# A change to a kernel

A Trainium2 kernel in raw Bass. Each change is traced through the code before it is run; then its result is given, and at the end why.

## The inputs

From the reference program:

~~~python
kernel_name = 'mk_adaln_ffn_d2_seqx_r4_dd6d52'
~~~

The reference program's inputs, by name, type and shape:

~~~text
x: float32 [128, 64, 1024]
cond_128: float32 [128, 128]
fside_S_0: float32 [64]
L0_cond_W0: float32 [128, 128]
L0_cond_b0: float32 [128]
L0_cond_W1: float32 [128, 128]
L0_cond_b1: float32 [128]
L0_cond_W2: float32 [128, 8]
L0_cond_b2: float32 [8]
L0_cond_weight: float32 [8, 64, 64, 1]
L0_cond_bias_k: float32 [8, 64]
L0_ffn_A: float32 [1024, 128]
L0_ffn_B: float32 [1024, 128]
L0_ffn_bias: float32 [1024]
L1_cond_weight: float32 [64, 16, 9]
L1_cond_c_weight: float32 [64, 128]
L1_ffn_W_up: float32 [1024, 1024]
L1_ffn_gate_w: float32 [4, 1024]
L1_ffn_expert_bias: float32 [4]
L1_ffn_lora_A: float32 [4, 8, 1024]
L1_ffn_lora_B: float32 [4, 1024, 8]
~~~

## The kernel

This version passes the check below.

~~~python
import concourse.bass as bass
from concourse import mybir
from contextlib import ExitStack
NB = 128
C = 64
L = 1024
RK = 128
E = 4
R = 8
NG = 4
NS = 32
NT = 64
WC = 36 + L
CH = [(0, 292), (548, 512), (292, 256)]
OFF = [36, 0, 0]
SL = [(0, 2), (4, 8), (2, 4)]
XR = 6
YR = 3
def adaln_ffn(nc, xT, xP, mlp, wkx, Bd, Ad, biasP, ccT, fsX, Td, Wd, Ld, ebias, out):
    fp32 = mybir.dt.float32
    f32r = mybir.dt.float32r
    ALU = mybir.AluOpType
    ACT = mybir.ActivationFunctionType
    AX = mybir.AxisListType
    agbD = nc.dram_tensor("agb_scratch", (NB, C), fp32, kind="Internal").ap()
    aggD = nc.dram_tensor("agg_scratch", (NB, C, C), fp32, kind="Internal").ap()
    ctx = ExitStack()
    with ctx:
        place = {"": (nc.sbuf_base + 31) // 32 * 32}
        def sb(name, shape, dt=fp32):
            size = 4
            for n in shape[1:]:
                size *= n
            place[name] = place[""]
            place[""] += (size + 31) // 32 * 32
            assert place[""] <= nc.sbuf_usable_end, (name, place[""], nc.sbuf_usable_end)
            return nc.alloc_sbuf_tensor_at(name, shape, dt, offset=place[name])
        def over(name, base, shape, start=0, dt=fp32):
            return nc.alloc_sbuf_tensor_at(name, shape, dt, offset=place[base] + 4 * start)
        Wh = sb("Wh", [128, 8, WC], f32r)
        Wl = sb("Wl", [128, 8, WC], f32r)
        Wr = over("Wr", "Wl", [128, 8, WC])
        Ah = sb("Ah", [128, 8, 128], f32r)
        Al = sb("Al", [128, 8, 128], f32r)
        Ar = over("Ar", "Al", [128, 8, 128])
        Bh = sb("Bh", [128, 8, RK], f32r)
        Bl = sb("Bl", [128, 8, RK], f32r)
        Br = over("Br", "Bl", [128, 8, RK])
        Th = sb("Th", [128, NG, 3, 128], f32r)
        Tl = sb("Tl", [128, NG, 3, 128], f32r)
        Tr = over("Tr", "Tl", [128, NG, 3, 128])
        Ls = sb("Ls", [99, L], f32r)
        biasb = sb("biasb", [128, L])
        ident = sb("ident", [128, 128])
        agg = sb("agg", [128, 2, 128])
        cbn = sb("cbn", [128, NS, 2])
        cb3 = sb("cb3", [128, NT, 3])
        gsB = sb("gsB", [128, 36])
        csB = sb("csB", [128, 1])
        fsB = sb("fsB", [128, 2])
        ebb = sb("ebb", [128, E])
        wts = sb("wts", [128, E])
        low = sb("low", [128, 2])
        xTh = sb("xTh", [128, 8, 256], f32r)
        xTl = sb("xTl", [128, 8, 256], f32r)
        xTr = over("xTr", "xTl", [128, 8, 256])
        u = sb("u", [128, 256])
        agb = sb("agb", [128, 256])
        v = over("v", "u", [128, 256])
        vh = sb("vh", [128, 2, 2, 4, 16], f32r)
        vl = sb("vl", [128, 2, 2, 4, 16], f32r)
        x1 = sb("x1", [128, XR, 8, 129])
        Xr = sb("Xr", [128, 8, 129])
        Xl = sb("Xl", [128, 2, 3, 8, 64], f32r)
        Xd = over("Xd", "Xl", [128, 2, 3, 8, 64])
        Xh = sb("Xh", [128, 2, 3, 8, 64], f32r)
        yh = sb("yh", [128, YR, 8, 128], f32r)
        yl = sb("yl", [128, YR, 8, 128], f32r)
        yr = over("yr", "yl", [128, YR, 8, 128])
        osb = sb("osb", [128, 8, 128])
        zl = sb("zl", [128, E + E * R])
        lg = sb("lg", [128, E])
        mx = sb("mx", [128, 1])
        sc = sb("sc", [128, E])
        m2 = sb("m2", [128, 1])
        zm = sb("zm", [128, E * R])
        zs = sb("zs", [128, 99])
        zst = sb("zst", [99, 128], f32r)
        O = [ctx.enter_context(nc.psum_tensor(f"O{i}", [128, 512], fp32)) for i in range(3)]
        F = [ctx.enter_context(nc.psum_tensor(f"F{i}", [128, 512], fp32)) for i in range(5)]
        small = over("small", "Xh", [128, 1024])
        pack = small[:, 0:402]
        condT = pack[:, 0:128]
        W0s = pack[:, 128:256]
        W1s = pack[:, 256:384]
        W2s = pack[:, 384:392]
        b2s = pack[:, 392:400]
        b0s = pack[:, 400:401]
        b1s = pack[:, 401:402]
        h1 = small[:, 416:544]
        h2 = small[:, 544:672]
        att = small[:, 672:680]
        atn = small[:, 680:688]
        nmx = small[:, 688:689]
        ssum = small[:, 689:690]
        rs = small[:, 690:691]
        ccs = small[:, 704:768]
        agbs = small[:, 768:832]
        ats = over("ats", "Xh", [128, 24], 1024)
        atsT = over("atsT", "Xh", [24, 128], 1056, f32r)
        wkr = over("wkr", "yh", [24, C * C + C])
        wks = over("wks", "yh", [24, C * C + C], 0, f32r)
        wkh = over("wkh", "Wh", [24, C * C + C], 4 * WC, f32r)
        stage = over("stage", "x1", [128, C * C], 2 * 8 * 129)
        ccX = over("ccX", "yl", [128, 2, 4, 2, 4, 16], 1088)
        onesr = over("onesr", "yl", [128, 128], 2112, f32r)
        Lr = over("Lr", "Xh", [96, L], 1536)
        Xr2 = over("Xr2", "yl", [128, 8, 129], 2240)
        def sem(name):
            return ctx.enter_context(nc.semaphore(name))
        g_con, g_wk, g_cc = (sem(n) for n in ("g_con", "g_wk", "g_cc"))
        d_mlp, d_wk, d_b, d_a, d_bi, d_cc, d_fs, d_t, d_l, d_eb = (
            sem(n) for n in ("d_mlp", "d_wk", "d_b", "d_a", "d_bi", "d_cc", "d_fs", "d_t", "d_l", "d_eb"))
        d_w = [sem(f"d_w{k}") for k in range(8)]
        d_z, d_abw, d_gw, d_ag, d_gg, d_st = (
            sem(n) for n in ("d_z", "d_abw", "d_gw", "d_ag", "d_gg", "d_st"))
        d_x = [sem(f"d_x{j}") for j in range(XR)]
        d_rx = [sem(f"d_rx{q}") for q in range(2)]
        p_mlp, p_ag, p_agb, p_b, p_cb, p_ws = (sem(n) for n in ("p_mlp", "p_ag", "p_agb", "p_b", "p_cb", "p_ws"))
        p_u, p_tu, p_v, p_o, p_p, p_c, p_cc, p_zt, p_dl = (sem(n) for n in ("p_u", "p_tu", "p_v", "p_o", "p_p", "p_c", "p_cc", "p_zt", "p_dl"))
        a_mlp, a_wk, a_b, a_ag, a_a, a_t, a_l, a_w, a_ws = (sem(n) for n in ("a_mlp", "a_wk", "a_b", "a_ag", "a_a", "a_t", "a_l", "a_w", "a_ws"))
        a_txh, a_u, a_tu, a_vh, a_xs, a_bi, a_pc, a_yh, a_zt = (sem(n) for n in ("a_txh", "a_u", "a_tu", "a_vh", "a_xs", "a_bi", "a_pc", "a_yh", "a_zt"))
        v_mlp, v_wk, v_ag, v_agb, v_b, v_cs, v_a, v_t, v_cb, v_l, v_w, v_ws = (
            sem(n) for n in ("v_mlp", "v_wk", "v_ag", "v_agb", "v_b", "v_cs", "v_a", "v_t", "v_cb", "v_l", "v_w", "v_ws"))
        v_txl, v_v, v_vl, v_x1, v_d, v_xs, v_ty, v_yl, v_z, v_f = (sem(n) for n in ("v_txl", "v_v", "v_vl", "v_x1", "v_d", "v_xs", "v_ty", "v_yl", "v_z", "v_f"))
        AGB = (O[0], O[1], O[2], F[0], F[1], F[2], F[3], O[0])
        def wkc(j):
            return slice(1024 * j, 1024 * j + (1024 if j < 3 else 1088))
        def pbank(s, g):
            return O[1] if s == 0 and g % 2 == 1 else F[4]
        def raw(s, q):
            return Xr2 if s == 0 and q == 1 else Xr
        def x1_half(s, i):
            o = x1[:, (2 * s + i // 2) % XR]
            return o[:, 0:4, 1:129] if i % 2 == 0 else o[:, 4:8, 0:128]
        block = ctx.enter_context(nc.Block())
        @block.sync
        def _(sp):
            def load_xT(s):
                if s >= NS:
                    return
                if s > 0:
                    sp.wait_ge(p_u, s)
                sp.dma_start(xTr[:, :, :], xT[s]).then_inc(d_z, 16)
            def load_x(t):
                if t >= NT:
                    return
                if t >= XR:
                    sp.wait_ge(v_f, 3 * (t - XR) + 3)
                sp.dma_start(x1[:, t % XR], xP[t]).then_inc(d_x[t % XR], 16)
            def load_agb(s):
                if s >= NS:
                    return
                sp.wait_ge(v_v, s)
                src = agbD[4 * s:4 * s + 4, :].rearrange("(a b) o -> a (b o)", a=1).broadcast_to([128, 256])
                sp.dma_start(agb[:, :], src).then_inc(d_ag, 16)
            def load_agg(s):
                if s >= NS:
                    return
                sp.wait_ge(p_v, s)
                if s == 1:
                    sp.wait_ge(d_gw, 16)
                for h in range(2):
                    src = aggD[4 * s + h:4 * s + 4:2, :, :].rearrange("t i o -> i t o")
                    sp.dma_start(agg[64 * h:64 * h + 64, :, 64 * h:64 * h + 64], src).then_inc(d_gg, 16)
            def rx(s, q):
                if s >= NS:
                    return
                sp.wait_ge(v_x1, 4 * s + 2 * q + 2)
                if s > 0:
                    sp.wait_ge(v_xs, 2 * s + q)
                for g in range(2):
                    for b in range(4):
                        p0 = 64 * g + 16 * b
                        sp.dma_start(raw(s, q)[:, 4 * g + b, :], x1[p0:p0 + 16, (2 * s + q) % XR, :, :]).then_inc(d_rx[q], 16)
            def store(t):
                sp.wait_ge(v_f, 3 * t + 3)
                sp.dma_start(out[t], osb[:, :, :]).then_inc(d_st, 16)
            sp.dma_start(pack, mlp).then_inc(d_mlp, 16)
            sp.dma_start(wkr[:, :], wkx).then_inc(d_wk, 16)
            load_xT(0)
            sp.dma_start(Br[:, :, :], Bd).then_inc(d_b, 16)
            sp.dma_start(ccs, ccT).then_inc(d_cc, 16)
            sp.dma_start(fsB[:, :], fsX).then_inc(d_fs, 16)
            sp.dma_start(ebb[:, :], ebias.rearrange("(a n) -> a n", a=1).broadcast_to([128, E])).then_inc(d_eb, 16)
            sp.dma_start(Ar[:, :, :], Ad).then_inc(d_a, 16)
            sp.dma_start(Tr[:, :, 0:2, :], Td).then_inc(d_t, 16)
            sp.dma_start(biasb[:, :], biasP.rearrange("(o n) -> o n", o=1).broadcast_to([128, L])).then_inc(d_bi, 16)
            load_x(0)
            load_x(1)
            for k in range(8):
                sp.dma_start(Wr[:, k, :], Wd[:, k, :]).then_inc(d_w[k], 16)
            sp.dma_start(Lr[:, :], Ld).then_inc(d_l, 16)
            load_xT(1)
            load_agb(1)
            rx(0, 0)
            sp.wait_ge(d_gw, 16)
            load_x(2)
            load_x(3)
            load_agg(1)
            load_xT(2)
            load_agg(2)
            load_agb(2)
            load_x(4)
            load_x(5)
            rx(1, 0)
            rx(1, 1)
            for it in range(NS):
                load_xT(it + 3)
                load_agg(it + 3)
                load_agb(it + 3)
                rx(it + 2, 0)
                store(2 * it)
                load_x(2 * it + 6)
                rx(it + 2, 1)
                store(2 * it + 1)
                load_x(2 * it + 7)
            sp.wait_ge(d_st, 16 * NT)
        @block.gpsimd
        def _(pool):
            pool.memset(ident[:, :], 0.0).then_inc(g_con, 1)
            pool.memset(low[:, :], 1.0).then_inc(g_con, 1)
            pool.wait_ge(g_con, 1)
            pool.affine_select(out=ident[:, :], in_=ident[:, :], compare_op=ALU.not_equal,
                               fill=1.0, base=0, pattern=[[-1, 128]], channel_multiplier=1).then_inc(g_con, 1)
            pool.wait_ge(g_con, 2)
            pool.affine_select(out=low[:, 0:1], in_=low[:, 0:1], compare_op=ALU.is_ge, fill=0.0, base=-16,
                               pattern=[[0, 1]], channel_multiplier=1).then_inc(g_con, 1)
            pool.affine_select(out=low[:, 1:2], in_=low[:, 1:2], compare_op=ALU.is_ge, fill=0.0, base=-98,
                               pattern=[[0, 1]], channel_multiplier=1).then_inc(g_con, 1)
            pool.memset(agg[:, :, :], 0.0).then_inc(g_con, 1)
            pool.wait_ge(d_wk, 16)
            pool.tensor_copy(wkh[:, wkc(0)], wkr[:, wkc(0)]).then_inc(g_wk, 1)
            pool.tensor_copy(wkh[:, wkc(1)], wkr[:, wkc(1)]).then_inc(g_wk, 1)
            pool.memset(onesr[:, :].bitcast(fp32), 1.0).then_inc(g_con, 1)
            for i in range(E):
                pool.memset(wts[:, i:i + 1], float(E - i)).then_inc(g_con, 1)
            pool.memset(ccX[:, :, :, :, :, :], 0.0).then_inc(g_cc, 1)
            pool.wait_ge(d_cc, 16)
            pool.wait_ge(g_cc, 1)
            for b in range(4):
                pool.tensor_copy(ccX[:, :, b, :, b, :], ccs.rearrange("p (q g n) -> p q g n", q=2, g=2)).then_inc(g_cc, 1)
        @block.scalar
        def _(act):
            def copy(dst, src):
                return act.activation(dst, src, ACT.Copy)
            def txh(s):
                if s >= NS:
                    return
                act.wait_ge(d_z, 16 * (s + 1))
                copy(xTh[:, :, :], xTr[:, :, :]).then_inc(a_txh, 1)
            def ut(s):
                if s >= NS:
                    return
                act.wait_ge(p_u, s + 1)
                if s > 0:
                    act.wait_ge(v_vl, s)
                copy(u[:, :], F[4][:, 0:256]).then_inc(a_u, 1)
            def tuu(s):
                if s >= NS:
                    return
                act.wait_ge(p_tu, s + 1)
                copy(u[:, :], F[4][:, 0:256]).then_inc(a_tu, 1)
            def vhi(s):
                if s >= NS:
                    return
                act.wait_ge(v_v, s + 1)
                copy(vh[:, :, :, :, :].rearrange("p q g b n -> p b (q g) n"),
                     v[:, :].rearrange("p (b g n) -> p b g n", b=4, g=4)).then_inc(a_vh, 1)
            def bias(s):
                if s >= NS:
                    return
                for i in range(4):
                    if s == 0 and i == 0:
                        act.wait_ge(d_bi, 16)
                    if s == 0:
                        act.wait_ge((v_ag, a_ag)[(3 + i) % 2 == 0], (3 + i) // 2 + 1)
                    if s == 1:
                        act.wait_ge(v_ty, i + 1)
                    if s == 2:
                        act.wait_ge(v_x1, 4 + i + 1)
                    if s > 2:
                        act.wait_ge(v_ty, 4 * (s - 2) + i + 1)
                    copy(F[i][:, :], biasb[:, 512 * (i % 2):512 * (i % 2) + 512]).then_inc(a_bi, 1)
            def xs(s, q):
                if s >= NS:
                    return
                act.wait_ge(v_d, 2 * s + q + 1)
                copy(Xh[:, q, 2], raw(s, q)[:, :, 1:128:2])
                copy(Xh[:, q, 0:2], Xd[:, q, 0:2]).then_inc(a_xs, 1)
            def pc(s, g):
                if s >= NS:
                    return
                act.wait_ge(p_p, 4 * s + g + 1)
                if s == 0:
                    act.wait_ge(v_x1, g + 1)
                elif s + 1 < NS:
                    act.wait_ge(v_x1, 4 * (s + 1) + g + 1)
                else:
                    act.wait_ge(v_ty, 4 * (s - 1) + g + 1)
                copy(F[g][:, :].rearrange("p (b e i) -> p b e i", b=4, e=2),
                     pbank(s, g)[:, 0:256].rearrange("p (b i) -> p b i", b=4).unsqueeze(2).broadcast_to([128, 4, 2, 64])).then_inc(a_pc, 1)
            def ys(s, q):
                if s >= NS:
                    return
                t = 2 * s + q
                act.wait_ge(v_ty, 4 * s + 2 * q + 2)
                copy(yh[:, t % YR], yr[:, t % YR]).then_inc(a_yh, 1)
            def zt(t):
                act.wait_ge(p_zt, t + 1)
                copy(zst[:, :], O[2][0:99, 0:128]).then_inc(a_zt, 1)
            def evac(c):
                act.wait_ge(p_ag, c + 1)
                copy(stage[:, 512 * c:512 * c + 512], AGB[c][:, :]).then_inc(a_ag, 1)
            def w(k):
                act.wait_ge(d_w[k], 16)
                copy(Wh[:, k, :], Wr[:, k, :]).then_inc(a_w, 1)
            act.wait_ge(p_mlp, 1)
            act.activation(h1, F[4][:, 0:128], ACT.Gelu, bias=b0s).then_inc(a_mlp, 1)
            act.wait_ge(p_mlp, 2)
            act.activation(h2, F[4][:, 128:256], ACT.Gelu, bias=b1s).then_inc(a_mlp, 1)
            act.wait_ge(v_mlp, 2)
            act.activation(atn, att, ACT.Exp, bias=nmx, accum_out=ssum).then_inc(a_mlp, 1)
            act.wait_ge(d_wk, 16)
            copy(wkh[:, wkc(2)], wkr[:, wkc(2)]).then_inc(a_wk, 1)
            copy(wkh[:, wkc(3)], wkr[:, wkc(3)]).then_inc(a_wk, 1)
            act.wait_ge(d_b, 16)
            copy(Bh[:, :, :], Br[:, :, :]).then_inc(a_b, 1)
            txh(0)
            evac(0)
            evac(2)
            evac(4)
            evac(6)
            act.wait_ge(v_ag, 4)
            act.wait_ge(a_ag, 4)
            act.wait_ge(g_con, 6)
            for b in range(4):
                h, t = b % 2, b // 2
                act.dma_start(agg[64 * h:64 * h + 64, t, 64 * h:64 * h + 64],
                              stage[b:b + 1, :].rearrange("p (i o) -> p i o", i=C)).then_inc(d_gg, 16)
            act.wait_ge(v_agb, 1)
            act.dma_start(agbD, agbs).then_inc(d_abw, 16)
            act.wait_ge(d_a, 16)
            copy(Ah[:, :, :], Ar[:, :, :]).then_inc(a_a, 1)
            w(0)
            act.wait_ge(d_abw, 16)
            act.dma_start(agb[:, :], agbD[0:4, :].rearrange("(a b) o -> a (b o)", a=1).broadcast_to([128, 256])).then_inc(d_ag, 16)
            act.dma_start(aggD.rearrange("n i o -> n (i o)"), stage[:, :]).then_inc(d_gw, 16)
            act.wait_ge(v_t, 1)
            copy(Th[:, :, :, :], Tr[:, :, :, :]).then_inc(a_t, 1)
            w(1)
            ut(0)
            tuu(0)
            bias(0)
            w(2)
            w(3)
            vhi(0)
            act.wait_ge(v_wk, 4)
            for k in range(4, 8):
                w(k)
            act.wait_ge(p_cb, 2)
            act.wait_ge(d_abw, 16)
            act.wait_ge(v_x1, 4)
            for g in range(2):
                for b in range(4):
                    p0 = 64 * g + 16 * b
                    act.dma_start(raw(0, 1)[:, 4 * g + b, :], x1[p0:p0 + 16, 1, :, :]).then_inc(d_rx[1], 16)
            act.wait_ge(d_l, 16)
            copy(Ls[0:96, :], Lr[:, :]).then_inc(a_l, 1)
            txh(1)
            xs(0, 0)
            act.wait_ge(v_l, 1)
            xs(0, 1)
            for c in range(3):
                act.wait_ge(p_ws, c + 1)
                copy(Ls[96:99, 128 * SL[c][0]:128 * SL[c][1]], O[c][96:99, OFF[c]:CH[c][1]]).then_inc(a_ws, 1)
            ut(1)
            tuu(1)
            vhi(1)
            pc(0, 0)
            pc(0, 1)
            pc(0, 2)
            ys(0, 0)
            pc(0, 3)
            ys(0, 1)
            bias(1)
            txh(2)
            xs(1, 0)
            bias(2)
            for it in range(NS):
                ut(it + 2)
                tuu(it + 2)
                vhi(it + 2)
                xs(it + 1, 1)
                zt(2 * it)
                txh(it + 3)
                pc(it + 1, 0)
                pc(it + 1, 1)
                pc(it + 1, 2)
                ys(it + 1, 0)
                pc(it + 1, 3)
                xs(it + 2, 0)
                ys(it + 1, 1)
                zt(2 * it + 1)
                bias(it + 3)
        @block.vector
        def _(dve):
            def txl(s, h):
                if s >= NS:
                    return
                dve.wait_ge(a_txh, s + 1)
                part = slice(4 * h, 4 * h + 4)
                dve.tensor_tensor(xTl[:, part, :], xTr[:, part, :], xTh[:, part, :].bitcast(fp32), ALU.subtract).then_inc(v_txl, 1)
            def vv(s):
                if s >= NS:
                    return
                dve.wait_ge(p_v, s + 1)
                dve.wait_ge(d_ag, 16 * (s + 1))
                if s == 0:
                    dve.wait_ge(v_cs, 1)
                else:
                    dve.wait_ge(v_vl, s)
                dve.scalar_tensor_tensor(out=v[:, :], in0=agb[:, :], scalar=csB[:, 0:1], in1=F[4][:, 0:256],
                                         op0=ALU.mult, op1=ALU.add).then_inc(v_v, 1)
            def vlo(s):
                if s >= NS:
                    return
                dve.wait_ge(a_vh, s + 1)
                dve.tensor_tensor(vl[:, :, :, :, :].rearrange("p q g b n -> p b (q g) n"),
                                  v[:, :].rearrange("p (b g n) -> p b g n", b=4, g=4),
                                  vh[:, :, :, :, :].bitcast(fp32).rearrange("p q g b n -> p b (q g) n"),
                                  ALU.subtract).then_inc(v_vl, 1)
            def addx(s, i):
                if s >= NS:
                    return
                if i % 2 == 0:
                    t = 2 * s + i // 2
                    dve.wait_ge(d_x[t % XR], 16 * (t // XR + 1))
                dve.wait_ge(p_o, 4 * s + i + 1)
                dst = x1_half(s, i)
                dve.tensor_tensor(dst, F[i][:, :].rearrange("p (c a) -> p c a", c=4), dst, ALU.add).then_inc(v_x1, 1)
            def xd(s, q):
                if s >= NS:
                    return
                dve.wait_ge(d_rx[q], 128 * (s + 1))
                if s > 0:
                    dve.wait_ge(p_c, 4 * (s - 1) + 2 * q + 2)
                x_ = raw(s, q)
                dve.tensor_tensor(Xd[:, q, 0], x_[:, :, 0:128:2], x_[:, :, 1:128:2], ALU.subtract)
                dve.tensor_tensor(Xd[:, q, 1], x_[:, :, 2:129:2], x_[:, :, 1:128:2], ALU.subtract).then_inc(v_d, 1)
            def xs(s, q):
                if s >= NS:
                    return
                dve.wait_ge(a_xs, 2 * s + q + 1)
                dve.tensor_tensor(Xl[:, q, 2], raw(s, q)[:, :, 1:128:2], Xh[:, q, 2].bitcast(fp32), ALU.subtract)
                dve.tensor_tensor(Xl[:, q, 0:2], Xd[:, q, 0:2], Xh[:, q, 0:2].bitcast(fp32), ALU.subtract).then_inc(v_xs, 1)
            def ty(s, g):
                if s >= NS:
                    return
                t = 2 * s + g // 2
                if g % 2 == 0 and t >= YR:
                    dve.wait_ge(p_cc, 3 * (t - YR) + 3)
                dve.wait_ge(p_c, 4 * s + g + 1)
                dve.transpose(yr[:, t % YR].rearrange("p (k r) (g b n) -> p g b k r n", r=2, g=2, b=4)[:, g % 2],
                              F[g][:, :].rearrange("p (b i) -> p b i", i=32)).then_inc(v_ty, 1)
            def ys(s, q):
                if s >= NS:
                    return
                t = 2 * s + q
                dve.wait_ge(a_yh, t + 1)
                dve.tensor_tensor(yl[:, t % YR], yr[:, t % YR], yh[:, t % YR].bitcast(fp32), ALU.subtract).then_inc(v_yl, 1)
            def zc(t):
                zz = zs[:, 0:96].rearrange("p (t n) -> p t n", t=3)
                dve.wait_ge(p_cc, 3 * t + 1)
                dve.scalar_tensor_tensor(out=zl[:, :], in0=gsB[:, :], scalar=cbn[:, t // 2, t % 2:t % 2 + 1], in1=O[0][:, 0:36],
                                         op0=ALU.mult, op1=ALU.add).then_inc(v_z, 1)
                if t > 0:
                    dve.wait_ge(p_zt, t)
                dve.tensor_copy(zs[:, 96:99].bitcast(f32r), cb3[:, t, :])
                dve.wait_ge(v_z, 8 * t + 1)
                dve.tensor_tensor(lg[:, :], zl[:, 0:4], ebb[:, :], ALU.add).then_inc(v_z, 1)
                dve.wait_ge(v_z, 8 * t + 2)
                dve.reduce_max(mx[:, :], lg[:, :], AX.X).then_inc(v_z, 1)
                dve.wait_ge(v_z, 8 * t + 3)
                dve.scalar_tensor_tensor(out=sc[:, :], in0=lg[:, :], scalar=mx[:, 0:1], in1=wts[:, :],
                                         op0=ALU.is_equal, op1=ALU.mult).then_inc(v_z, 1)
                dve.wait_ge(v_z, 8 * t + 4)
                dve.reduce_max(m2[:, :], sc[:, :], AX.X).then_inc(v_z, 1)
                dve.wait_ge(v_z, 8 * t + 5)
                dve.scalar_tensor_tensor(out=zm[:, :].rearrange("p (e r) -> p e r", e=E),
                                         in0=sc[:, :].unsqueeze(2).broadcast_to([128, E, R]), scalar=m2[:, 0:1],
                                         in1=zl[:, E:E + E * R].rearrange("p (e r) -> p e r", e=E),
                                         op0=ALU.is_equal, op1=ALU.mult).then_inc(v_z, 1)
                dve.wait_ge(v_z, 8 * t + 6)
                dve.tensor_copy(zz[:, 0::2, :].bitcast(f32r), zm[:, :].unsqueeze(1).broadcast_to([128, 2, 32])).then_inc(v_z, 1)
                dve.wait_ge(v_z, 8 * t + 7)
                dve.tensor_tensor(zz[:, 1, :].bitcast(f32r), zm[:, :], zz[:, 0, :], ALU.subtract).then_inc(v_z, 1)
            def f(t, c):
                lo, hi = SL[c]
                xs_ = x1[:, t % XR, lo:hi, 1:129] if c != 1 else x1[:, t % XR, lo:hi, 0:128]
                if c == 0 and t > 0:
                    dve.wait_ge(d_st, 16 * t)
                dve.wait_ge(p_dl, 3 * t + c + 1)
                dve.tensor_tensor(osb[:, lo:hi, :], O[c][:, OFF[c]:CH[c][1]].rearrange("p (c a) -> p c a", c=hi - lo), xs_,
                                  ALU.add).then_inc(v_f, 1)
            def evac(c):
                dve.wait_ge(p_ag, c + 1)
                dve.tensor_copy(stage[:, 512 * c:512 * c + 512], AGB[c][:, :]).then_inc(v_ag, 1)
            def w(k):
                dve.wait_ge(a_w, k + 1)
                dve.tensor_tensor(Wl[:, k, :], Wr[:, k, :], Wh[:, k, :].bitcast(fp32), ALU.subtract).then_inc(v_w, 1)
            dve.wait_ge(p_mlp, 3)
            dve.tensor_tensor(att, F[4][:, 384:392], b2s, ALU.add).then_inc(v_mlp, 1)
            dve.wait_ge(v_mlp, 1)
            dve.tensor_reduce(nmx, att, AX.X, ALU.max, negate=True).then_inc(v_mlp, 1)
            dve.wait_ge(a_mlp, 3)
            dve.reciprocal(rs, ssum).then_inc(v_mlp, 1)
            dve.wait_ge(v_mlp, 3)
            dve.tensor_scalar(att, atn, rs, None, ALU.mult).then_inc(v_mlp, 1)
            dve.wait_ge(v_mlp, 4)
            dve.tensor_copy(ats[:, 16:24].bitcast(f32r), att).then_inc(v_mlp, 1)
            dve.wait_ge(v_mlp, 5)
            dve.tensor_tensor(ats[:, 8:16].bitcast(f32r), ats[:, 16:24], att, ALU.subtract).then_inc(v_mlp, 1)
            dve.tensor_scalar(ats[:, 0:8].bitcast(f32r), ats[:, 16:24], -1.0, None, ALU.mult).then_inc(v_mlp, 1)
            dve.wait_ge(g_con, 5)
            for j in range(4):
                if j < 2:
                    dve.wait_ge(g_wk, j + 1)
                else:
                    dve.wait_ge(a_wk, j - 1)
                dve.scalar_tensor_tensor(out=wks[:, wkc(j)], in0=wkr[:, wkc(j)], scalar=low[0:24, 0:1], in1=wkh[:, wkc(j)].bitcast(fp32),
                                         op0=ALU.mult, op1=ALU.subtract).then_inc(v_wk, 1)
                if j == 0:
                    dve.wait_ge(p_mlp, 4)
                    dve.tensor_copy(atsT[:, :], O[0][0:24, 0:128]).then_inc(v_mlp, 1)
            evac(1)
            dve.wait_ge(a_b, 1)
            dve.tensor_tensor(Bl[:, :, :], Br[:, :, :], Bh[:, :, :].bitcast(fp32), ALU.subtract).then_inc(v_b, 1)
            evac(3)
            evac(5)
            evac(7)
            dve.wait_ge(p_agb, 1)
            dve.tensor_copy(agbs, F[4][:, 256:320]).then_inc(v_agb, 1)
            txl(0, 0)
            txl(0, 1)
            dve.wait_ge(a_a, 1)
            dve.tensor_tensor(Al[:, :, :], Ar[:, :, :], Ah[:, :, :].bitcast(fp32), ALU.subtract).then_inc(v_a, 1)
            dve.wait_ge(d_t, 16)
            dve.tensor_tensor(Tr[:, :, 2, :], Tr[:, :, 0, :], Tr[:, :, 1, :], ALU.add).then_inc(v_t, 1)
            dve.wait_ge(p_b, 1)
            dve.tensor_copy(csB[:, :], O[2][:, 64:65]).then_inc(v_cs, 1)
            w(0)
            dve.wait_ge(a_t, 1)
            dve.tensor_tensor(Tl[:, :, :, :], Tr[:, :, :, :], Th[:, :, :, :].bitcast(fp32), ALU.subtract).then_inc(v_t, 1)
            w(1)
            dve.wait_ge(d_fs, 16)
            dve.wait_ge(p_cb, 2)
            for q in range(2):
                dve.tensor_scalar(cbn[:, :, q], O[2][:, 32 * q:32 * q + 32], fsB[:, q:q + 1], None, ALU.add).then_inc(v_cb, 1)
            cbf = cbn[:, :, :].rearrange("p s q -> p (s q)")
            dve.wait_ge(v_cb, 2)
            dve.tensor_copy(cb3[:, :, 2].bitcast(f32r), cbf).then_inc(v_cb, 1)
            vv(0)
            w(2)
            vlo(0)
            w(3)
            addx(0, 0)
            addx(0, 1)
            addx(0, 2)
            addx(0, 3)
            for k in range(4, 8):
                w(k)
            dve.wait_ge(a_l, 1)
            dve.tensor_tensor(Ls[64:96, :], Lr[64:96, :], Ls[64:96, :].bitcast(fp32), ALU.subtract).then_inc(v_l, 1)
            xd(0, 0)
            xd(0, 1)
            xs(0, 0)
            xs(0, 1)
            txl(1, 0)
            txl(1, 1)
            dve.wait_ge(v_cb, 3)
            dve.tensor_tensor(cb3[:, :, 1].bitcast(f32r), cb3[:, :, 2], cbf, ALU.subtract).then_inc(v_cb, 1)
            dve.tensor_scalar(cb3[:, :, 0].bitcast(f32r), cb3[:, :, 2], -1.0, None, ALU.mult).then_inc(v_cb, 1)
            dve.wait_ge(a_ws, 1)
            dve.tensor_copy(gsB[:, :], O[0][:, 0:36]).then_inc(v_ws, 1)
            for c in range(3):
                lo, hi = 128 * SL[c][0], 128 * SL[c][1]
                dve.wait_ge(a_ws, c + 1)
                dve.scalar_tensor_tensor(out=Ls[96:99, lo:hi], in0=O[c][96:99, OFF[c]:CH[c][1]], scalar=low[96:99, 1:2],
                                         in1=Ls[96:99, lo:hi].bitcast(fp32), op0=ALU.mult, op1=ALU.subtract).then_inc(v_ws, 1)
            vv(1)
            vlo(1)
            ty(0, 0)
            ty(0, 1)
            ys(0, 0)
            ty(0, 2)
            ty(0, 3)
            ys(0, 1)
            for i in range(4):
                addx(1, i)
            xd(1, 0)
            txl(2, 0)
            txl(2, 1)
            xs(1, 0)
            dve.wait_ge(d_eb, 16)
            dve.wait_ge(v_cb, 5)
            for it in range(NS):
                t = 2 * it
                xd(it + 1, 1)
                zc(t)
                vv(it + 2)
                vlo(it + 2)
                xs(it + 1, 1)
                addx(it + 2, 0)
                addx(it + 2, 1)
                f(t, 0)
                addx(it + 2, 2)
                addx(it + 2, 3)
                f(t, 1)
                txl(it + 3, 0)
                ty(it + 1, 0)
                ty(it + 1, 1)
                txl(it + 3, 1)
                f(t, 2)
                xd(it + 2, 0)
                ys(it + 1, 0)
                ty(it + 1, 2)
                ty(it + 1, 3)
                zc(t + 1)
                xs(it + 2, 0)
                ys(it + 1, 1)
                f(t + 1, 0)
                f(t + 1, 1)
                f(t + 1, 2)
        @block.tensor
        def _(pe):
            def unit_u(s):
                if s >= NS:
                    return
                pe.wait_ge(v_txl, 2 * s + 2)
                if s == 0:
                    pe.wait_ge(v_b, 1)
                    pe.wait_ge(v_agb, 1)
                else:
                    pe.wait_ge(v_v, s)
                if s > 1:
                    pe.wait_ge(a_pc, 4 * (s - 1))
                for c in range(8):
                    pe.matmul(F[4][:, 0:256], Bh[:, c, :], xTh[:, c, :], start=c == 0, stop=False)
                    pe.matmul(F[4][:, 0:256], Bh[:, c, :], xTl[:, c, :], start=False, stop=False)
                    last = pe.matmul(F[4][:, 0:256], Bl[:, c, :], xTh[:, c, :], start=False, stop=c == 7)
                last.then_inc(p_u, 1)
            def unit_tu(s):
                if s >= NS:
                    return
                pe.wait_ge(a_u, s + 1)
                pe.transpose(F[4][:, 0:128], u[:, 0:128], ident[:, :])
                pe.transpose(F[4][:, 128:256], u[:, 128:256], ident[:, :]).then_inc(p_tu, 1)
            def unit_v(s):
                if s >= NS:
                    return
                pe.wait_ge(a_tu, s + 1)
                pe.wait_ge(d_gg, 32 * s + 64)
                pe.matmul(F[4][:, 0:128], u[:, 0:128], agg[:, 0, :], start=True, stop=True)
                pe.matmul(F[4][:, 128:256], u[:, 128:256], agg[:, 1, :], start=True, stop=True).then_inc(p_v, 1)
            def unit_o(s, i):
                if s >= NS:
                    return
                q, h = i // 2, i % 2
                if i == 0:
                    pe.wait_ge(v_vl, s + 1)
                if s == 0 and i == 0:
                    pe.wait_ge(v_a, 1)
                pe.wait_ge(a_bi, 4 * s + i + 1)
                for n_, (w, m) in enumerate(((vh, Ah), (vh, Al), (vl, Ah))):
                    last = pe.matmul(F[i][:, :], w[:, q].rearrange("p g b n -> p (g b n)"),
                                     m[:, 4 * h:4 * h + 4, :].rearrange("p c a -> p (c a)"), start=False, stop=n_ == 2,
                                     skip_group_check=True)
                last.then_inc(p_o, 1)
            def unit_p(s, g):
                if s >= NS:
                    return
                if g % 2 == 0:
                    pe.wait_ge(v_xs, 2 * s + g // 2 + 1)
                if s == 0 and g == 0:
                    pe.wait_ge(v_t, 2)
                if g == 0:
                    pe.wait_ge(v_v, min(s + 2, NS))
                elif s > 0:
                    pe.wait_ge(a_pc, 4 * s + g)
                elif g > 1:
                    pe.wait_ge(a_pc, g - 1)
                b0 = 4 * (g % 2)
                for n_, (w, m) in enumerate(((Th, Xh), (Tl, Xh), (Th, Xl))):
                    last = pe.matmul(pbank(s, g)[:, 0:256], w[:, g, 2, :], m[:, g // 2, 2, b0:b0 + 4, :].rearrange("p b i -> p (b i)"),
                                     start=n_ == 0, stop=n_ == 2)
                last.then_inc(p_p, 1)
            def unit_c(s, g):
                if s >= NS:
                    return
                pe.wait_ge(a_pc, 4 * s + g + 1)
                b0 = 4 * (g % 2)
                dst = F[g][:, :].rearrange("p (b e i) -> p e b i", b=4, e=2)
                for e in range(2):
                    for n_, (w, m) in enumerate(((Th, Xh), (Tl, Xh), (Th, Xl))):
                        last = pe.matmul(dst[:, e], w[:, g, e, :], m[:, g // 2, e, b0:b0 + 4, :],
                                         start=False, stop=n_ == 2, skip_group_check=True)
                last.then_inc(p_c, 1)
            def step_c(t, c, k):
                c0, w_ = CH[c]
                if c == 0 and k == 0:
                    pe.wait_ge(v_yl, t + 1)
                if t == 0 and k == 0:
                    pe.wait_ge(v_ws, c + 2)
                if t > 0 and k == 0:
                    pe.wait_ge(v_f, 3 * (t - 1) + c + 1)
                if c == 2 and k == 0:
                    pe.wait_ge(a_zt, t + 1)
                for n_, (w, m) in enumerate(((yh, Wh), (yh, Wl), (yl, Wh))):
                    last = pe.matmul(O[c][:, 0:w_], w[:, t % YR, k, :], m[:, k, c0:c0 + w_],
                                     start=k == 0 and n_ == 0, stop=k == 7 and n_ == 2)
                if k == 7:
                    last.then_inc(p_cc, 1)
            def unit_zt(t):
                pe.wait_ge(v_z, 8 * t + 8)
                if t > 0:
                    pe.wait_ge(v_f, 3 * t)
                else:
                    pe.wait_ge(v_ws, 4)
                pe.transpose(O[2][0:99, 0:128], zs[:, :], ident[:, :]).then_inc(p_zt, 1)
            def unit_dl(t, c):
                if c == 0:
                    pe.wait_ge(a_zt, t + 1)
                if t == 0 and c == 0:
                    pe.wait_ge(v_l, 1)
                    pe.wait_ge(v_ws, 4)
                pe.matmul(O[c][:, OFF[c]:CH[c][1]], zst[:, :], Ls[:, 128 * SL[c][0]:128 * SL[c][1]], start=False, stop=True,
                          skip_group_check=True).then_inc(p_dl, 1)
            def agg_(c):
                pe.wait_ge(v_wk, c // 2 + 1)
                if c == 0:
                    pe.wait_ge(v_mlp, 8)
                if c == 7:
                    pe.wait_ge(a_ag, 1)
                pe.matmul(AGB[c][:, :], atsT[:, :], wks[:, 512 * c:512 * c + 512], start=True, stop=True).then_inc(p_ag, 1)
            def wsum(c):
                c0, w_ = CH[c]
                for k in range(8):
                    if c == 0:
                        pe.wait_ge(v_w, k + 1)
                    pe.matmul(O[c][:, 0:w_], onesr[:, :], Wh[:, k, c0:c0 + w_], start=k == 0, stop=False)
                    last = pe.matmul(O[c][:, 0:w_], onesr[:, :], Wl[:, k, c0:c0 + w_], start=False, stop=k == 7)
                last.then_inc(p_ws, 1)
            pe.wait_ge(d_mlp, 16)
            pe.matmul(F[4][:, 0:128], W0s, condT, start=True, stop=True).then_inc(p_mlp, 1)
            pe.wait_ge(a_mlp, 1)
            pe.matmul(F[4][:, 128:256], W1s, h1, start=True, stop=True).then_inc(p_mlp, 1)
            pe.wait_ge(a_mlp, 2)
            pe.matmul(F[4][:, 384:392], h2, W2s, start=True, stop=True).then_inc(p_mlp, 1)
            pe.wait_ge(g_con, 3)
            pe.wait_ge(v_mlp, 7)
            pe.transpose(O[0][0:24, 0:128], ats[:, :], ident[:, :]).then_inc(p_mlp, 1)
            for c in range(8):
                agg_(c)
            pe.matmul(F[4][:, 256:320], atsT[:, :], wks[:, 4096:4160], start=True, stop=True).then_inc(p_agb, 1)
            pe.wait_ge(a_ag, 2)
            pe.wait_ge(v_b, 1)
            pe.wait_ge(g_con, 7)
            for c in range(8):
                pe.matmul(O[2][:, 64:66], Bh[:, c, :], onesr[:, 0:2], start=c == 0, stop=False)
                last = pe.matmul(O[2][:, 64:66], Bl[:, c, :], onesr[:, 0:2], start=False, stop=c == 7)
            last.then_inc(p_b, 1)
            unit_u(0)
            unit_tu(0)
            pe.wait_ge(g_cc, 5)
            pe.wait_ge(v_cs, 1)
            for q in range(2):
                for b in range(4):
                    last = pe.matmul(O[2][:, 32 * q:32 * q + 32], ccX[:, q, b].rearrange("p g b n -> p (g b n)"),
                                     condT[:, b:128:4], start=b == 0, stop=b == 3)
                last.then_inc(p_cb, 1)
            unit_v(0)
            for i in range(4):
                unit_o(0, i)
            wsum(0)
            wsum(1)
            wsum(2)
            unit_u(1)
            unit_tu(1)
            unit_v(1)
            pe.wait_ge(v_ws, 3)
            unit_p(0, 0)
            unit_p(0, 1)
            unit_c(0, 0)
            unit_p(0, 2)
            unit_c(0, 1)
            unit_p(0, 3)
            unit_c(0, 2)
            unit_c(0, 3)
            for i in range(4):
                unit_o(1, i)
            for it in range(NS):
                for n in range(48):
                    t = 2 * it + n // 24
                    step_c(t, n % 24 // 8, n % 8)
                    if n == 3:
                        unit_u(it + 2)
                    if n == 7:
                        unit_tu(it + 2)
                    if n == 9:
                        unit_v(it + 2)
                    if n % 24 == 12:
                        unit_zt(t)
                    if n % 24 == 14:
                        unit_dl(t, 0)
                    if n % 24 == 15:
                        unit_dl(t, 1)
                    if n % 24 == 23:
                        unit_dl(t, 2)
                    if n in (13, 14, 15, 16):
                        unit_o(it + 2, n - 13)
                    if n in (18, 21, 26, 30):
                        unit_c(it + 1, {18: 0, 21: 1, 26: 2, 30: 3}[n])
                    if n in (16, 18, 22, 26):
                        unit_p(it + 1, {16: 0, 18: 1, 22: 2, 26: 3}[n])
_INS = ['x', 'cond_128', 'fside_S_0', 'L0_cond_W0', 'L0_cond_b0', 'L0_cond_W1', 'L0_cond_b1', 'L0_cond_W2', 'L0_cond_b2',
        'L0_cond_weight', 'L0_cond_bias_k', 'L0_ffn_A', 'L0_ffn_B', 'L0_ffn_bias', 'L1_cond_weight', 'L1_cond_c_weight',
        'L1_ffn_W_up', 'L1_ffn_gate_w', 'L1_ffn_expert_bias', 'L1_ffn_lora_A', 'L1_ffn_lora_B']
def laid_out(np, x, cond, fside, W0, b0, W1, b1, W2, b2, wk, bias_k, A, B, fbias, cw, ccw, Wup, gate, ebias, loA, loB):
    pos = np.array([[8 * a + (r + 4) % 8 for a in range(128)] for r in range(8)])
    row = np.array([[8 * (2 * (32 * (k // 2 % 2) + p % 32) + k // 4) + 2 * (p // 32) + k % 2 for k in range(8)] for p in range(128)])
    xT = x.reshape(NS, 256, 8, 128).transpose(0, 3, 2, 1)
    xt = x.reshape(NS, 4, 2, 2, 16, L).transpose(0, 2, 3, 1, 4, 5).reshape(NT, 128, L)[:, :, pos]
    xP = np.zeros((NT, 128, 8, 129), np.float32)
    xP[:, :, 0:4, 1:129] = xt[:, :, 0:4]
    xP[:, :, 4:8, 0:128] = xt[:, :, 4:8]
    biasP = fbias[pos.reshape(-1)]
    condT = cond.T
    mlp = np.concatenate([condT, W0, W1, W2, np.broadcast_to(b2[None, :], (128, 8)), b0[:, None], b1[:, None]], axis=1)
    wkx = np.concatenate([wk.reshape(8, C, C).transpose(0, 2, 1).reshape(8, C * C), bias_k], axis=1)
    wkx = np.concatenate([wkx, wkx, wkx], axis=0)
    Bd = B.reshape(8, 128, RK).transpose(1, 0, 2)
    Ad = A[pos].transpose(2, 0, 1)
    fsX = np.broadcast_to(fside.reshape(2, 2, 1, 16), (2, 2, 4, 16)).reshape(2, 128).T
    Td = np.zeros((16, 8, NG, 2, 8, 16), np.float32)
    for r in range(8):
        for o in range(8):
            for blk in range(2):
                k = 8 * blk + r - o
                if 0 <= k <= 8:
                    Td[:, r, :, blk, o, :] = cw[:, :, k].reshape(NG, 16, 16).transpose(2, 0, 1)
    Td = Td.reshape(128, NG, 2, 128)
    cols = np.concatenate([gate, loA.reshape(E * R, L), Wup[pos.reshape(-1)]], axis=0)
    Wd = cols.T[row]
    Ld = loB[:, pos.reshape(-1), :].transpose(0, 2, 1).reshape(E * R, L)
    Ld = np.concatenate([Ld, Ld, Ld], axis=0)
    return dict(xT=xT, xP=xP, mlp=mlp, wkx=wkx, Bd=Bd, Ad=Ad, biasP=biasP, ccT=ccw.T, fsX=fsX, Td=Td, Wd=Wd, Ld=Ld, ebias=ebias)
def kernel(**inputs):
    import numpy as _np
    import concourse.bacc as _bacc
    from concourse import mybir as _mybir
    from concourse.bass_utils import run_bass_kernel_spmd as _run
    nc = _bacc.Bacc("TRN2", target_bir_lowering=False, num_devices=1, dynamic_dma_scratch_size=1024)
    arrays, args = {}, []
    for name, a in laid_out(_np, *[_np.asarray(inputs[n]) for n in _INS]).items():
        a = _np.ascontiguousarray(a)
        arrays[f"in_{name}_dram"] = a
        args.append(nc.dram_tensor(f"in_{name}_dram", a.shape, _mybir.dt.from_np(a.dtype), kind="ExternalInput").ap())
    o = nc.dram_tensor("out_0_dram", (NT, 128, 8, 128), _mybir.dt.float32, kind="ExternalOutput").ap()
    adaln_ffn(nc, *args, o)
    r = _run(nc, [arrays], core_ids=[0])
    o = _np.asarray(r.results[0]["out_0_dram"]).reshape(NS, 2, 2, 4, 16, 8, 128)
    o = o.transpose(0, 3, 1, 2, 4, 6, 5)
    return _np.ascontiguousarray(_np.concatenate([o[..., 4:8], o[..., 0:4]], axis=-1)).reshape(NB, C, L)
~~~

## The check

Each version is built for the chip and then run in the instruction-level simulator with its race detector on. The run must end, and the outputs must be finite and agree with the reference within bounds. A version can fail by a data race, a semaphore race, a deadlock, NaN or inf, wrong values, a read of memory that it has not written, or a refusal by the build. The simulator fills memory that was never written with NaN and refuses most reads of bytes that still belong to an earlier tile.

## Change 1, to the kernel above

~~~diff
--- before.py
+++ after.py
@@ -169,7 +169,11 @@
                     return
                 sp.wait_ge(p_v, s)
                 if s == 1:
-                    sp.wait_ge(d_gw, 16)
+                    for b in range(4):
+                        h, t = b % 2, b // 2
+                        sp.dma_start(agg[64 * h:64 * h + 64, t, 64 * h:64 * h + 64],
+                                     stage[4 + b:5 + b, :].rearrange("p (i o) -> p i o", i=C)).then_inc(d_gg, 16)
+                    return
                 for h in range(2):
                     src = aggD[4 * s + h:4 * s + 4:2, :, :].rearrange("t i o -> i t o")
                     sp.dma_start(agg[64 * h:64 * h + 64, :, 64 * h:64 * h + 64], src).then_inc(d_gg, 16)
@@ -202,12 +206,13 @@
                 sp.dma_start(Wr[:, k, :], Wd[:, k, :]).then_inc(d_w[k], 16)
             sp.dma_start(Lr[:, :], Ld).then_inc(d_l, 16)
             load_xT(1)
+            load_agg(1)
             load_agb(1)
             rx(0, 0)
             sp.wait_ge(d_gw, 16)
+            sp.wait_ge(d_gg, 128)
             load_x(2)
             load_x(3)
-            load_agg(1)
             load_xT(2)
             load_agg(2)
             load_agb(2)
@@ -670,7 +675,7 @@
                 if s >= NS:
                     return
                 pe.wait_ge(a_tu, s + 1)
-                pe.wait_ge(d_gg, 32 * s + 64)
+                pe.wait_ge(d_gg, 32 * s + 64 + 32 * min(s, 1))
                 pe.matmul(F[4][:, 0:128], u[:, 0:128], agg[:, 0, :], start=True, stop=True)
                 pe.matmul(F[4][:, 128:256], u[:, 128:256], agg[:, 1, :], start=True, stop=True).then_inc(p_v, 1)
             def unit_o(s, i):
~~~

### Trace

1. The diff, hunk by hunk.
- `load_agg`, s == 1: the `d_gw` wait and the two DRAM reads of `aggD` give way to four SP DMAs from `stage` rows 4 to 7 into `agg`, each adding 16 to `d_gg`, then `return`.
- SP prologue: `load_agg(1)` moves ahead of `load_agb(1)` and `rx(0, 0)`. `sp.wait_ge(d_gg, 128)` is added before `load_x(2)`.
- `unit_v`: the `d_gg` threshold gains `32 * min(s, 1)`.

2. Are these the same values in the same places? The old source was `aggD[4 * s + h:4 * s + 4:2]`, so for s = 1 block (h, t) holds batch 4 + h + 2t. With h = b % 2 and t = b // 2, b = h + 2t, so row 4 + b is that batch. `aggD` is itself a copy of `stage[:, :]`, and `(i o)` splits identically. One row of 4096 floats fills 64 × 64. Operand forms match ACT's s = 0 DMAs; ACT and SP are both HWDGE issuers in the Trainium skill's DMA page. The values agree.

3. Who writes `stage` rows 4..7 before SP reads them? ACT and DVE `evac` write all 128 rows in eight chunks. SP holds no `v_ag` or `a_ag` wait, and the `d_gw` wait has gone from this branch. Its wait is `p_v` ≥ 1. That comes from `unit_v(0)`, which waited for `d_gg` ≥ 64. Those 64 come from the four ACT DMAs, issued after `act.wait_ge(v_ag, 4)` and `act.wait_ge(a_ag, 4)`. All chunks are therefore complete through a semaphore chain.

4. Can something overwrite `stage` first? It starts 2 × 8 × 129 = 2064 floats into `x1` and ends at 6160, inside slots 2 to 5 (2064..6192). `load_x(0)` and `load_x(1)` fill slots 0 and 1 only. `load_x(2)` and `load_x(3)` now follow both `d_gw` ≥ 16 and `d_gg` ≥ 128 on SP; `load_x(4)` and `load_x(5)` come later. `addx(1, i)` writes slots 2 and 3 only after `d_x[2]` and `d_x[3]`. The Trainium skill's DMA page says the full completion count means the data has landed, so the reads are finished. The added 128 wait closes this WAR hazard.

5. Does the early write into `agg` meet PE's s = 0 reads? `p_v` is incremented by the second matmul of `unit_v(0)`, and the skill has matmuls completing in program order. `p_v` ≥ 1 covers both reads. The targets are the same diagonal blocks, whose s = 0 DMA writes completed before that matmul, and the Pool zeros elsewhere remain.

6. `d_gg` counts. s = 0: 4 × 16 = 64, threshold 64 + 0 = 64. s = 1: 64 more, total 128, threshold 32 + 64 + 32 = 128. s = 2: 32 more, total 160, threshold 160. s = 16: 128 + 15 × 32 = 608, threshold 512 + 96 = 608. s = 31: 128 + 30 × 32 = 1088, threshold 992 + 96 = 1088. Can increments of different generations meet a wait? The s = 1 DMAs are issued after the 64 wait has passed; `load_agg(2)` needs `p_v` ≥ 2, after PE's 128 wait, and SP's own 128 wait precedes it on the queue. Each threshold is the whole total that can exist then.

7. Can the new order stall? SP reaches `load_agg(1)` after `load_xT(1)`, which waits for `p_u` ≥ 1. `p_v` ≥ 1 needs `tuu(0)`, the ACT DMAs, `v_cs` and `g_cc`; the required input loads, including the `Wr` pieces for `w(0)` and `w(1)`, are already issued. None needs `load_agb(1)` or `rx(0, 0)`. `load_agb(1)` needs `v_v` ≥ 1, which itself follows `p_v` ≥ 1, while `vv(0)` takes `agb` from the ACT load. SP's 128 wait needs only DMAs already issued. No cycle appears.

8. Does removing the inner `d_gw` wait expose later `aggD` reads? The prologue `sp.wait_ge(d_gw, 16)` remains, and `load_agg(2)` comes after it. s = 1 no longer reads DRAM, so no unwritten DRAM is read.

9. Weighing: no fault was found. The riskiest access is SP's read of `stage[4 + b:5 + b, :]` out of memory that `x1` reuses; `sp.wait_ge(d_gg, 128)` closes its end and `sp.wait_ge(p_v, s)` its beginning. The forecast is that the version runs clean with unchanged values.

Verdict before the run: it passes the check (chance of passing: 95 in 100).

### Result

The version passed the check. It also gave the right result on a Trainium2 chip.

## Why change 1 passed

A near version failed with a data race:

~~~text
RaceCondition: Single-core race (core 0)
WRITE(x1_81) without proper synchronization with prior op READ(stage_104) that updates d_gg to 80, but this WRITE only waited on d_gg >= 64. Both are SDMA packets (numbered per (queue, engine) ring, over the whole run, in the order their producers registered them): prior is packets on HWDGE queue of SP (qSPDynamicHW) engines 0,1,2,3,4,5,6,7,8,9,10,11,12,13,14,15 (#22 on engine 0); current is packets on HWDGE queue of SP (qSPDynamicHW) engines 0,1,2,3,4,5,6,7,8,9,10,11,12,13,14,15 (#35 on engine 0): the two DMAs spray these bytes over their engines differently (or the simulator does not know wh [cut]
[cut]
~~~

From that version to this one:

~~~diff
--- before.py
+++ after.py
@@ -211,4 +211,5 @@
             rx(0, 0)
             sp.wait_ge(d_gw, 16)
+            sp.wait_ge(d_gg, 128)
             load_x(2)
             load_x(3)
~~~

The easiest place to break is the reuse of memory. `stage` is laid over `x1` from float 2064 to 6160, inside slots 2 to 5 (2064 to 6192). Change 1 makes SP read `stage[4 + b:5 + b, :]` by DMA, and the same SP queue soon issues `load_x(2)` and `load_x(3)`, which overwrite the first half of those rows. The old wait `sp.wait_ge(d_gw, 16)` covers only ACT's copy of `stage` to `aggD`, not the four new reads.

The added `sp.wait_ge(d_gg, 128)` covers them: ACT's four DMAs give 64 and SP's four give 64, so 128 is reached only when every read has completed. The DMA page of the Trainium skill supplies the rule: sharing a queue does not order two DMAs across engines, over which their packets may be spread (only within one ring does a later write come after an earlier read); waiting for the first one's full completion count does.

The near version lacks exactly that line. Its message names WRITE(`x1_81`) against READ(`stage_104`), a read that brings `d_gg` to 80, while the write had only waited for 64. The 64 is what SP inherits through `p_v` from `unit_v(0)`; 80 is the first SP read. The writer is likely `load_x(2)`, since the message does not name the slot.

The trace in hindsight. The forecast was right. Step 4 decided it: it placed `stage` in slots 2 to 5 and closed the overwrite with the `d_gg` wait, which the near version's message confirms. Steps 3, 5 and 6 recount correctly: `p_v` ≥ 1 follows `d_gg` ≥ 64 and both matmuls of `unit_v(0)`; thresholds run 64, 128, 160, 608, 1088.

The pass settles, for the simulator, the doubts of step 7 about a stall and of step 6 about mixed increments; the chip run also gave the right result.

To carry over. When a change adds a DMA read of a buffer whose memory later loads reuse, check that the overwriting load waits for that read's full completion count, directly or through a semaphore chain, even when both are issued on the same queue but may spread those bytes differently over the engines; a wait for another reader of the buffer need not cover it, as `d_gw` here does not.
